# A change to a kernel

A Trainium2 kernel in Tile for eight cores. Each change is traced through the code before it is run; then its result is given, and at the end why.

## The inputs

From the reference program:

~~~python
kernel_name = 'mk_adj_resnorm_d2_adj_r2_e45fdf'
~~~

The reference program's inputs, by name, type and shape, before any split over the cores:

~~~text
x: bfloat16 [64, 128, 128]
adj: bfloat16 [64, 128, 128]
L0_gnn_widths: bfloat16 [20]
L0_gnn_offsets: bfloat16 [20]
L0_gnn_w_in2f: bfloat16 [128, 128]
L0_gnn_fw1: bfloat16 [20, 128]
L0_gnn_fb1: bfloat16 [128]
L0_gnn_fw2: bfloat16 [128, 128]
L0_gnn_fb2: bfloat16 [128]
L0_gnn_ow1: bfloat16 [128, 128]
L0_gnn_ob1: bfloat16 [128]
L0_gnn_ow2: bfloat16 [128, 128]
L0_gnn_ob2: bfloat16 [128]
L1_gnn_W: bfloat16 [128, 128]
L1_gnn_b: bfloat16 [128]
~~~

## The kernel

This version passes the check below. Lines that stand in the diff are not repeated here, as marked.

~~~python
import math
import concourse.bass as bass
import concourse.tile as tile
from concourse import mybir
F32 = mybir.dt.float32
BF16 = mybir.dt.bfloat16
I16 = mybir.dt.int16
ACT = mybir.ActivationFunctionType
ALU = mybir.AluOpType
P = 128
B = 8
NS = 7
NO = 16
R = 20
LOG2 = math.log(2.0)
# ... lines 16 to 23 stand in the diff
def kernel(tc, ins, outs):
    nc = tc.nc
    out = outs[0][:, :, :]
    ins = {k: v[tuple(slice(None) for _ in v.shape)] for k, v in ins.items()}
# ... lines 28 to 36 stand in the diff
            return ppt.tile(list(shape), dt, name=name, tag="t")
        def psh(name, shape=(P, 512), dt=F32):
            return pph.tile(list(shape), dt, name=name, tag="h")
# ... lines 40 to 50 stand in the diff
        fw2 = sb("fw2", [P, P])
        ow1 = sb("ow1", [P, P])
        ow2 = sb("ow2", [P, P])
        Wn = sb("Wn", [P, P])
        fb1 = sb("fb1", [P, 1])
        ob1 = sb("ob1", [P, 1])
        rows = sb("rows", [1, 3, P])
        sp.dma_start(out=w_in[:], in_=ins["L0_gnn_w_in2f"])
        sp.dma_start(out=fb1[:], in_=ins["L0_gnn_fb1"].unsqueeze(1))
        sp.dma_start(out=fw2[:], in_=ins["L0_gnn_fw2"])
        sp.dma_start(out=rows[:, 0, :], in_=ins["L0_gnn_fb2"].unsqueeze(0))
        sp.dma_start(out=ow1[:], in_=ins["L0_gnn_ow1"])
        sp.dma_start(out=ob1[:], in_=ins["L0_gnn_ob1"].unsqueeze(1))
        sp.dma_start(out=ow2[:], in_=ins["L0_gnn_ow2"])
        sp.dma_start(out=rows[:, 1, :], in_=ins["L0_gnn_ob2"].unsqueeze(0))
        sp.dma_start(out=Wn[:], in_=ins["L1_gnn_W"])
# ... lines 67 to 81 stand in the diff
        pool.iota(K16[:, :, 0], pattern=[[1, B * P]], base=0, channel_multiplier=0)
        c128 = sb("c128", [P, B, NS], I16)
# ... lines 84 to 138 stand in the diff
                                     op0=ALU.is_lt, op1=ALU.mult)
            for b in range(4 * h, 4 * h + 4):
                dve.max(out=K8[:, b, :], in_=K32[:, b * P:(b + 1) * P])
# ... lines 142 to 157 stand in the diff
                pe.matmul(psD[0:120, (g - g0) * P:(g - g0 + 1) * P], lhsT=dx[:, g, :, :].rearrange("p r u -> p (r u)"),
                          rhs=ident[:], start=True, stop=True)
            act.activation(FT[:, g0:g1, :].rearrange("p g n -> p (g n)"), psD[0:120, 0:(g1 - g0) * P],
                           ACT.Derivative_Erf, bias=nbias[:], scale=scl[:])
# ... lines 162 to 167 stand in the diff
                          in1=c128[:].unsqueeze(2).to_broadcast([P, B, 2, NS]), op=ALU.subtract)
        snw = sb("snw", [P, B, NS], F32)
        snr = sn[:].rearrange("p (b s) -> p b s", s=NS)
        dve.scalar_tensor_tensor(out=snw[:], in0=d8[:, 0:56].rearrange("p (b s) -> p b s", s=NS), scalar=0.0,
# ... lines 172 to 300 stand in the diff
                for s in range(s0, s1):
                    q = b * NS + s
                    pe.matmul(pH[:, (s - s0) * P:(s - s0 + 1) * P], lhsT=fw1_bd[:, q % 6, :], rhs=FT[:, q // 6, :],
                              start=True, stop=True)
# ... lines 305 to 312 stand in the diff
                else:
# ... lines 314 to 439 stand in the diff
                pe.matmul(psN[:, b * P:(b + 1) * P], lhsT=A[:, 4 * h + b, :], rhs=DG[:, 4 * h + b, :], start=True, stop=True)
# ... lines 441 to 455 stand in the diff
~~~

## The check

Each version is built for the chip and then run in the instruction-level simulator with its race detector on. The run must end, and the outputs must be finite and agree with the reference within bounds. A version can fail by a data race, a semaphore race, a deadlock, NaN or inf, wrong values, a read of memory that it has not written, or a refusal by the build. The simulator fills memory that was never written with NaN and refuses most reads of bytes that still belong to an earlier tile. Tile gives a tile its slot at its first write; tiles of one tag take their slots in the order in which the code first writes them, while other ready work may be reordered; a deadlock over slots is found when the kernel is built.

## Change 1, to the kernel above

~~~diff
--- before.py
+++ after.py
@@ -16,8 +16,8 @@
 SQ = math.sqrt(math.pi) / 2
 EPS = 1e-5
 CORES = [list(range(8))]
-CHUNKS = ((0, 4), (4, 6), (6, 8))
-POOL_YW = (3, 4, 5, 6, 7)
+NC_ = 4
+POOL_YW = (2, 3, 4, 5, 6, 7)
 def input_shard_spec():
     s = (("core_a", "core_b", "hbm"), None, None)
     return {"x": s, "adj": s}
@@ -28,9 +28,9 @@
     pe, act, dve, pool, sp = nc.tensor, nc.scalar, nc.vector, nc.gpsimd, nc.sync
     with tc.sbuf_pool(name="const", bufs=1) as cp, \
          tc.sbuf_pool(name="work", bufs=3) as wp, \
-         tc.psum_pool(name="psA", bufs=1) as ppa, \
+         tc.psum_pool(name="psA", bufs=2) as ppa, \
          tc.psum_pool(name="psH", bufs=3) as pph, \
-         tc.psum_pool(name="psT", bufs=2) as ppt:
+         tc.psum_pool(name="psT", bufs=3) as ppt:
         def sb(name, shape, dt=BF16):
             return cp.tile(shape, dt, name=name)
         def pst(name, shape=(P, 512), dt=F32):
@@ -40,11 +40,11 @@
         A = sb("A", [P, B, P])
         X = sb("X", [P, B, P])
         adj = ins["adj"].rearrange("b i j -> i b j")
+        prm = sb("prm", [R, P + 2])
         sp.dma_start(out=A[:, 0:4, :], in_=adj[:, 0:4, :])
         act.dma_start(out=A[:, 4:8, :], in_=adj[:, 4:8, :])
-        prm = sb("prm", [R, P + 2])
         sp.dma_start(out=prm[:, 0:P], in_=ins["L0_gnn_fw1"])
-        act.dma_start(out=prm[:, P:P + 1], in_=ins["L0_gnn_widths"].unsqueeze(1))
+        sp.dma_start(out=prm[:, P:P + 1], in_=ins["L0_gnn_widths"].unsqueeze(1))
         sp.dma_start(out=prm[:, P + 1:P + 2], in_=ins["L0_gnn_offsets"].unsqueeze(1))
         act.dma_start(out=X[:], in_=ins["x"].rearrange("b i c -> i b c"))
         w_in = sb("w_in", [P, P])
@@ -67,15 +67,25 @@
         sp.dma_start(out=rows[:, 2, :], in_=ins["L1_gnn_b"].unsqueeze(0))
         ones = sb("ones", [P, P])
         ident = sb("ident", [P, P])
-        pool.memset(ones[:], 1.0)
+        halfpi = sb("halfpi", [P, 1], F32)
+        zc = sb("zc", [P, 1], F32)
+        epsc = sb("epsc", [P, 1], F32)
+        mhalf = sb("mhalf", [P, 4], F32)
+        nl = sb("nl", [P, 2, P])
+        sel6 = sb("sel6", [R, 6 * 121])
+        d8 = sb("d8", [P, 60])
+        hi = float(-0.69140625)
+        dve.memset(ones[:], 1.0)
+        dve.memset(halfpi[:], math.pi / 2)
+        dve.memset(zc[:], 0.0)
+        dve.memset(epsc[:], EPS)
+        dve.memset(mhalf[:], -0.5)
+        dve.memset(sel6[:], 0.0)
+        dve.memset(nl[:, 0, :], hi)
+        dve.memset(nl[:, 1, :], -LOG2 - hi)
+        dve.memset(d8[:], 0.0)
         pool.affine_select(out=ident[:], in_=ones[:], pattern=[[-1, P]], compare_op=ALU.is_equal,
                            fill=0.0, base=0, channel_multiplier=1)
-        selR = sb("selR", [R, R, 6])
-        pool.affine_select(out=selR[:], in_=ones[0:R, 0:120].rearrange("p (r u) -> p r u", u=6),
-                           pattern=[[-1, R], [0, 6]], compare_op=ALU.is_equal, fill=0.0, base=0, channel_multiplier=1)
-        selU = sb("selU", [6, R, 6])
-        pool.affine_select(out=selU[:], in_=ones[0:6, 0:120].rearrange("p (r u) -> p r u", u=6),
-                           pattern=[[0, R], [-1, 6]], compare_op=ALU.is_equal, fill=0.0, base=0, channel_multiplier=1)
         K32 = sb("K32", [P, B * P], F32)
         K16 = K32[:].bitcast(I16).rearrange("p (n t) -> p n t", t=2)
         KHI = K32[:].bitcast(BF16).rearrange("p (n t) -> p n t", t=2)
@@ -84,55 +94,48 @@
         pool.iota(c128[:], pattern=[[P, B], [0, NS]], base=0, channel_multiplier=0)
         iotaS = sb("iotaS", [P, P, NS])
         pool.iota(iotaS[:], pattern=[[1, P], [0, NS]], base=0, channel_multiplier=0, allow_small_or_imprecise_dtypes=True)
-        halfpi = sb("halfpi", [P, 1], F32)
-        pool.memset(halfpi[:], math.pi / 2)
-        zc = sb("zc", [P, 1], F32)
-        pool.memset(zc[:], 0.0)
-        nl = sb("nl", [P, 2, P])
-        hi = float(-0.69140625)
-        pool.memset(nl[:, 0, :], hi)
-        pool.memset(nl[:, 1, :], -LOG2 - hi)
-        epsc = sb("epsc", [P, 1], F32)
-        pool.memset(epsc[:], EPS)
-        mhalf = sb("mhalf", [P, 4], F32)
-        pool.memset(mhalf[:], -0.5)
         tri = sb("tri", [P, P])
         pool.affine_select(out=tri[:], in_=ones[:], pattern=[[1, P]], compare_op=ALU.is_gt,
                            fill=0.0, base=0, channel_multiplier=-1)
+        iota8 = sb("iota8", [P, 2, 8], F32)
+        pool.iota(iota8[:], pattern=[[0, 2], [1, 8]], base=0, channel_multiplier=0, allow_small_or_imprecise_dtypes=True)
+        vals = sb("vals", [P, NO, 4])
+        pool.iota(vals[:, :, 3], pattern=[[0, NO]], base=1, channel_multiplier=1, allow_small_or_imprecise_dtypes=True)
         iotaO = sb("iotaO", [P, P, NO])
         pool.iota(iotaO[:], pattern=[[1, P], [0, NO]], base=0, channel_multiplier=0, allow_small_or_imprecise_dtypes=True)
-        iota8 = sb("iota8", [P, 2, 8], F32)
-        pool.iota(iota8[:], pattern=[[0, 2], [1, 8]], base=0, channel_multiplier=0, allow_small_or_imprecise_dtypes=True)
+        jcolx = sb("jcolx", [P, B, P], I16)
+        pool.iota(jcolx[:], pattern=[[P, B], [0, P]], base=1, channel_multiplier=1)
         iota = sb("iota", [P, B * P], I16)
         pool.iota(iota[:], pattern=[[1, B * P]], base=0, channel_multiplier=0)
-        vals = sb("vals", [P, NO, 4])
-        pool.iota(vals[:, :, 3], pattern=[[0, NO]], base=1, channel_multiplier=1, allow_small_or_imprecise_dtypes=True)
-        jcolx = sb("jcolx", [P, B, P], I16)
-        pool.iota(jcolx[:], pattern=[[P, B], [0, P]], base=1, channel_multiplier=1)
+        selR = sb("selR", [R, R, 6])
+        dve.tensor_copy(out=selR[:], in_=ident[0:R, 0:R].unsqueeze(2).to_broadcast([R, R, 6]))
+        dve.tensor_copy(
+            out=sel6[:].rearrange("p (a b) -> p a b", b=121)[:, :, 0:120].rearrange("p a (r u) -> p a r u", u=6)[:, :, :, 0],
+            in_=ident[0:R, 0:R].unsqueeze(1).to_broadcast([R, 6, R]))
+        psBD = [psh(f"psBD{k}") for k in range(2)]
         psP = pst("psP")
-        pe.matmul(psP[0:120, 0:P + 2], lhsT=selR[:].rearrange("p r u -> p (r u)"), rhs=prm[:], start=True, stop=False)
-        pe.matmul(psP[0:120, P + 2:P + 8], lhsT=selU[:].rearrange("p r u -> p (r u)"), rhs=ident[0:6, 0:6],
-                  start=False, stop=True)
-        mk = sb("mk", [120, 6], F32)
+        pe.matmul(psP[0:120, 0:2], lhsT=selR[:].rearrange("p r u -> p (r u)"), rhs=prm[:, P:P + 2], start=True, stop=True)
+        for u in range(6):
+            pe.matmul(psBD[u // 3][0:120, (u % 3) * P:(u % 3 + 1) * P], lhsT=sel6[:, u * 120:(u + 1) * 120],
+                      rhs=prm[:, 0:P], start=True, stop=True)
         scl = sb("scl", [120, 1], F32)
         nbias = sb("nbias", [120, 1], F32)
         fw1_bd = sb("fw1_bd", [120, 6, P])
-        dve.tensor_copy(out=mk[:], in_=psP[0:120, P + 2:P + 8])
-        dve.reciprocal(scl[:], psP[0:120, P:P + 1])
-        dve.tensor_scalar(out=scl[:], in0=scl[:], scalar1=math.sqrt(0.5), scalar2=None, op0=ALU.mult)
-        dve.scalar_tensor_tensor(out=nbias[:], in0=psP[0:120, P + 1:P + 2], scalar=-1.0, in1=scl[:], op0=ALU.mult, op1=ALU.mult)
-        dve.tensor_tensor(out=fw1_bd[:], in0=psP[0:120, 0:P].unsqueeze(1).to_broadcast([120, 6, P]),
-                          in1=mk[:].unsqueeze(2).to_broadcast([120, 6, P]), op=ALU.mult)
         act.preload_act_table(ACT.Sin)
         AT = sb("AT", [P, B, P])
         ATf = AT[:].rearrange("p b i -> p (b i)")
-        psT = psh("psT", (P, B, P), BF16)
         K8 = sb("K8", [P, B, 8], F32)
-        SG = sb("SG", [P, B, P])
+        psT = pst("psT", (P, B, P), BF16)
         for h in range(2):
             for b in range(4 * h, 4 * h + 4):
                 pe.transpose(psT[:, b, :], A[:, b, :], ident[:])
             act.copy(out=AT[:, 4 * h:4 * h + 4, :], in_=psT[:, 4 * h:4 * h + 4, :])
+        for k in range(2):
+            dve.tensor_copy(out=fw1_bd[:, 3 * k:3 * k + 3, :].rearrange("p u g -> p (u g)"), in_=psBD[k][0:120, 0:3 * P])
+        dve.reciprocal(scl[:], psP[0:120, 0:1])
+        dve.tensor_scalar(out=scl[:], in0=scl[:], scalar1=math.sqrt(0.5), scalar2=None, op0=ALU.mult)
+        dve.scalar_tensor_tensor(out=nbias[:], in0=psP[0:120, 1:2], scalar=-1.0, in1=scl[:], op0=ALU.mult, op1=ALU.mult)
+        m5 = sb("m5", [P, B, P])
         for h in range(2):
             sl = slice(512 * h, 512 * h + 512)
             dve.scalar_tensor_tensor(out=KHI[:, sl, 1], in0=ATf[:, sl], scalar=5.0, in1=ATf[:, sl],
@@ -142,16 +145,17 @@
         K8f = K8[:].rearrange("p b s -> p (b s)")
         K8h = K8f.bitcast(BF16).rearrange("p (b s t) -> p b s t", s=8, t=2)
         K8l = K8f.bitcast(I16).rearrange("p (b s t) -> p b s t", s=8, t=2)
-        d8 = sb("d8", [P, 60])
-        dve.memset(d8[:], 0.0)
-        dve.tensor_copy(out=d8[:, 0:56].rearrange("p (b s) -> p b s", s=NS), in_=K8h[:, :, 0:NS, 1])
+        dve.tensor_scalar(out=d8[:, 0:56].rearrange("p (b s) -> p b s", s=NS), in0=K8h[:, :, 0:NS, 1], scalar1=0.0,
+                          scalar2=None, op0=ALU.max)
         dx = sb("dx", [P, 10, R, 6])
         dve.tensor_copy(out=dx[:], in_=d8[:].rearrange("p (g u) -> p g u", u=6).unsqueeze(2).to_broadcast([P, 10, R, 6]))
         sn = sb("sn", [P, 56], F32)
         act.activation(sn[:], d8[:, 0:56], ACT.Sin, bias=halfpi[:], scale=-math.pi / 10)
+        dve.tensor_scalar(out=m5[:], in0=AT[:], scalar1=5.0, scalar2=0.0, op0=ALU.min, op1=ALU.max)
+        YR = sb("YR", [P, B, 2, P])
+        act.activation(YR[:, :, 1, :], m5[:], ACT.Sin, bias=halfpi[:], scale=-math.pi / 10)
         FT = sb("FT", [120, 10, P])
         F0 = sb("F0", [120, 1])
-        act.activation(F0[:], zc[0:120, :], ACT.Derivative_Erf, bias=nbias[:], scale=scl[:])
         def radial(g0, g1):
             psD = psh("psD")
             for g in range(g0, g1):
@@ -162,6 +166,17 @@
         radial(0, 4)
         radial(4, 8)
         radial(8, 10)
+        act.activation(F0[:], zc[0:120, :], ACT.Derivative_Erf, bias=nbias[:], scale=scl[:])
+        psX = pst("psX", (P, B, P), BF16)
+        for b in range(B):
+            pe.transpose(psX[:, b, :], X[:, b, :], ident[:])
+        XT = sb("XT", [P, B, P])
+        act.copy(out=XT[:], in_=psX[:])
+        for h in range(2):
+            psY = pst("psY")
+            for b in range(4):
+                pe.matmul(psY[:, b * P:(b + 1) * P], lhsT=XT[:, 4 * h + b, :], rhs=w_in[:], start=True, stop=True)
+            act.copy(out=YR[:, 4 * h:4 * h + 4, 0, :], in_=psY[:].rearrange("p (b f) -> p b f", f=P))
         w2 = sb("w2", [P, B, 2, NS])
         idx2 = sb("idx2", [P, B, 2, NS])
         dve.tensor_tensor(out=idx2[:], in0=K8l[:, :, 0:NS, 0].unsqueeze(2).to_broadcast([P, B, 2, NS]),
@@ -172,129 +187,45 @@
                                  in1=snr, op0=ALU.is_gt, op1=ALU.mult)
         dve.tensor_tensor(out=w2[:], in0=snw[:].unsqueeze(2).to_broadcast([P, B, 2, NS]),
                           in1=snr.unsqueeze(2).to_broadcast([P, B, 2, NS]), op=ALU.mult)
-        KO = sb("KO", [P, B, P], F32)
-        for b in range(B):
-            dve.scalar_tensor_tensor(out=KO[:, b, :], in0=K32[:, b * P:(b + 1) * P], scalar=K8[:, b, 7:8],
-                                     in1=K32[:, b * P:(b + 1) * P], op0=ALU.is_lt, op1=ALU.mult)
-        O8 = sb("O8", [P, NO], F32)
-        dve.max(out=O8[:, 0:8], in_=K8[:, :, 7])
-        dve.max(out=O8[:, 8:16], in_=KO[:].rearrange("p b i -> p (b i)"))
-        O16 = O8[:].bitcast(I16).rearrange("p (s t) -> p s t", t=2)
-        OHI = O8[:].bitcast(BF16).rearrange("p (s t) -> p s t", t=2)
-        ov = sb("ov", [P, NO], F32)
-        cnt = sb("cnt", [P, 2], F32)
-        cntb = sb("cntb", [P, 2])
-        for k in range(2):
-            dve.tensor_scalar(out=ov[:, 8 * k:8 * k + 8], in0=OHI[:, 8 * k:8 * k + 8, 1], scalar1=0.0, scalar2=0.0,
-                              op0=ALU.is_gt, op1=ALU.add, accum_out=cnt[:, k:k + 1])
-        dve.tensor_copy(out=cntb[:], in_=cnt[:])
-        cb = sb("cb", [P, NO], I16)
-        dve.tensor_single_scalar(out=cb[:], in_=O16[:, :, 0], scalar=896, op=ALU.bitwise_and)
-        dve.tensor_copy(out=vals[:, :, 0], in_=OHI[:, :, 1])
-        dve.tensor_copy(out=vals[:, :, 2], in_=cb[:])
-        dve.tensor_tensor(out=vals[:, :, 1], in0=O16[:, :, 0], in1=cb[:], op=ALU.subtract)
-        psS = pst("psS")
-        pe.matmul(psS[:, 0:1], lhsT=tri[:], rhs=cntb[:, 0:1], start=True, stop=False)
-        pe.matmul(psS[:, 0:1], lhsT=tri[:], rhs=cntb[:, 1:2], start=False, stop=False)
-        pe.matmul(psS[:, 1:2], lhsT=tri[:], rhs=cntb[:, 0:1], start=False, stop=False)
-        pe.matmul(psS[:, 1:2], lhsT=tri[:], rhs=cntb[:, 1:2], start=False, stop=False)
-        pe.matmul(psS[:, 1:2], lhsT=ident[:], rhs=cntb[:, 0:1], start=False, stop=True)
-        big = sb("big", [P, 2, 8], F32)
-        pos = sb("pos", [P, 2, 8], F32)
-        posb = sb("posb", [P, NO])
-        dve.tensor_scalar(out=big[:].rearrange("p k s -> p (k s)"), in0=ov[:], scalar1=-1000.0, scalar2=1000.0,
-                          op0=ALU.mult, op1=ALU.add)
-        dve.tensor_tensor(out=big[:], in0=big[:], in1=iota8[:], op=ALU.add)
-        dve.tensor_tensor(out=posb[:].rearrange("p (k s) -> p k s", s=8), in0=psS[:, 0:2].unsqueeze(2).to_broadcast([P, 2, 8]),
-                          in1=big[:], op=ALU.add)
-        PS = sb("PS", [P, P, NO])
-        dve.tensor_tensor(out=PS[:], in0=iotaO[:], in1=posb[:].unsqueeze(1).to_broadcast([P, P, NO]), op=ALU.is_equal)
-        psV = pst("psV")
-        for s in range(NO):
-            pe.matmul(psV[:, 0:4], lhsT=PS[:, :, s], rhs=vals[:, s, :], start=(s == 0), stop=(s == NO - 1))
-        ovc = sb("ovc", [P, 5], F32)
-        ovb = sb("ovb", [P, 4])
-        dve.tensor_copy(out=ovc[:, 0:4], in_=psV[:, 0:4])
-        dve.tensor_copy(out=ovb[:], in_=psV[:, 0:4])
-        dve.tensor_tensor(out=ovc[:, 4:5], in0=ovc[:, 1:2], in1=ovc[:, 2:3], op=ALU.add)
-        psJ = pst("psJ")
-        pe.matmul(psJ[:, 0:P], lhsT=ovb[:, 2:3].to_broadcast([P, P]), rhs=ident[:], start=True, stop=False)
-        pe.matmul(psJ[:, 0:P], lhsT=ovb[:, 3:4].to_broadcast([P, P]), rhs=ident[:], start=False, stop=True)
-        jrow = sb("jrow", [P, P], I16)
-        dve.tensor_copy(out=jrow[:], in_=psJ[:, 0:P])
-        OHJ = sb("OHJ", [P, B, P])
-        dve.tensor_tensor(out=OHJ[:], in0=jcolx[:], in1=jrow[:].unsqueeze(1).to_broadcast([P, B, P]), op=ALU.is_equal)
         fb1f = sb("fb1f", [P, 1], F32)
         ob1f = sb("ob1f", [P, 1], F32)
         pool.tensor_copy(out=fb1f[:], in_=fb1[:])
         pool.tensor_copy(out=ob1f[:], in_=ob1[:])
+        crow = sb("crow", [1, P])
         psC = pst("psC")
-        pe.matmul(psC[:, 0:P], lhsT=nl[:, 0, :], rhs=fw2[:], start=True, stop=False)
-        pe.matmul(psC[:, 0:P], lhsT=nl[:, 1, :], rhs=fw2[:], start=False, stop=False)
-        pe.matmul(psC[:, 0:P], lhsT=ones[0:1, :], rhs=rows[:, 0, :], start=False, stop=True)
-        CW = sb("CW", [P, 2, P])
-        act.copy(out=CW[:, 0, :], in_=psC[:, 0:P])
-        psX = pst("psX", (P, B, P), BF16)
-        for b in range(B):
-            pe.transpose(psX[:, b, :], X[:, b, :], ident[:])
-        XT = sb("XT", [P, B, P])
-        act.copy(out=XT[:], in_=psX[:])
-        YR = sb("YR", [P, B, 2, P])
-        for h in range(2):
-            psY = pst("psY")
-            for b in range(4):
-                pe.matmul(psY[:, b * P:(b + 1) * P], lhsT=XT[:, 4 * h + b, :], rhs=w_in[:], start=True, stop=True)
-            act.copy(out=YR[:, 4 * h:4 * h + 4, 0, :], in_=psY[:].rearrange("p (b f) -> p b f", f=P))
-        m5 = sb("m5", [P, B, P])
-        dve.tensor_scalar(out=m5[:], in0=AT[:], scalar1=5.0, scalar2=0.0, op0=ALU.min, op1=ALU.max)
-        M = sb("M", [P, B, P])
-        dve.tensor_scalar(out=M[:], in0=AT[:], scalar1=0.0, scalar2=None, op0=ALU.is_equal)
-        SR = sb("SR", [P, B, P])
-        act.activation(SR[:], m5[:], ACT.Sin, bias=halfpi[:], scale=-math.pi / 10)
-        dve.tensor_tensor(out=YR[:, :, 1, :], in0=SR[:], in1=SR[:], op=ALU.mult)
+        pe.matmul(psC[0:1, 0:P], lhsT=nl[:, 0, 0:1], rhs=fw2[:], start=True, stop=False)
+        pe.matmul(psC[0:1, 0:P], lhsT=nl[:, 1, 0:1], rhs=fw2[:], start=False, stop=False)
+        pe.matmul(psC[0:1, 0:P], lhsT=ones[0:1, 0:1], rhs=rows[:, 0, :], start=False, stop=True)
+        act.copy(out=crow[:], in_=psC[0:1, 0:P])
         psZ = pst("psZ")
         pe.matmul(psZ[:, 0:1], lhsT=fw1_bd[:, 0, :], rhs=F0[:], start=True, stop=True)
         S0 = sb("S0", [P, 1])
         act.activation(S0[:], psZ[:, 0:1], ACT.Softplus, bias=fb1f[:], scale=SQ)
-        psZ2 = pst("psZ2")
-        pe.matmul(psZ2[:, 0:P], lhsT=S0[:, 0:1].to_broadcast([P, P]), rhs=fw2[:], start=True, stop=True)
-        act.copy(out=CW[:, 1, :], in_=psZ2[:, 0:P])
-        psN1 = pst("psN1")
-        for b in range(B):
-            pe.matmul(psN1[:, b:b + 1], lhsT=AT[:, b, :], rhs=ones[:, 0:1], start=True, stop=True)
-        rn = sb("rn", [P, B], F32)
-        dve.reciprocal(rn[:], psN1[:, 0:B])
-        DG = sb("DG", [P, B, P])
-        AN = sb("AN", [P, B, P])
-        WT = sb("WT", [P, P])
+        CW = sb("CW", [P, P])
+        YC = sb("YC", [P, B, P])
+        M = sb("M", [P, B, P])
         YW = sb("YW", [P, len(POOL_YW), NS, P])
-        for n, b in enumerate(POOL_YW):
-            pool.tensor_tensor(out=YW[:, n, :, :], in0=YR[:, b, 0:1, :].to_broadcast([P, NS, P]),
+        def weigh_y(b):
+            pool.tensor_tensor(out=YW[:, POOL_YW.index(b), :, :], in0=YR[:, b, 0:1, :].to_broadcast([P, NS, P]),
                                in1=w2[:, b, 0, :].unsqueeze(2).to_broadcast([P, NS, P]), op=ALU.mult)
-            if n == 0:
-                YC = sb("YC", [P, B, 2, P])
-                pool.tensor_tensor(out=YC[:], in0=YR[:, :, 0:1, :].to_broadcast([P, B, 2, P]),
-                                   in1=CW[:].unsqueeze(1).to_broadcast([P, B, 2, P]), op=ALU.mult)
-            if n == 1:
-                pool.tensor_tensor(out=DG[:], in0=ident[:].unsqueeze(1).to_broadcast([P, B, P]),
-                                   in1=rn[:].unsqueeze(2).to_broadcast([P, B, P]), op=ALU.mult)
-        psA = [ppa.tile([P, 512], F32, name=f"psA{c}") for c in range(len(CHUNKS))]
-        chunk_of = {b: (c, b - lo) for c, (lo, hi_) in enumerate(CHUNKS) for b in range(lo, hi_)}
+        for b in POOL_YW[:2]:
+            weigh_y(b)
         OH = sb("OH", [P, B, P, NS])
-        def agg(b):
-            c, k = chunk_of[b]
-            return psA[c][:, k * P:(k + 1) * P], k == 0
-        def main(b):
-            dve.tensor_tensor(out=OH[:, b, :, :].rearrange("p (i t) s -> p i (t s)", t=2),
-                              in0=iotaS[:].rearrange("p (i t) s -> p i (t s)", t=2),
+        psA = [None] * NC_
+        def onehot(b):
+            o = OH[:, b, :, :].rearrange("p (i t) s -> p i (t s)", t=2)
+            dve.tensor_tensor(out=o, in0=iotaS[:].rearrange("p (i t) s -> p i (t s)", t=2),
                               in1=idx2[:, b, :, :].rearrange("p t s -> p (t s)").unsqueeze(1).to_broadcast([P, 64, 2 * NS]),
                               op=ALU.is_equal)
             if b not in POOL_YW:
-                o = OH[:, b, :, :].rearrange("p (i t) s -> p i (t s)", t=2)
                 dve.tensor_tensor(out=o, in0=o,
                                   in1=w2[:, b, :, :].rearrange("p t s -> p (t s)").unsqueeze(1).to_broadcast([P, 64, 2 * NS]),
                                   op=ALU.mult)
-            pa, first = agg(b)
+        def main(b):
+            c, k = b // 2, b % 2
+            if k == 0:
+                psA[c] = ppa.tile([P, 512], F32, name="psA", tag="a")
+            pa = psA[c][:, k * P:(k + 1) * P]
             for s0, s1 in ((0, 4), (4, NS)):
                 n = s1 - s0
                 pH = psh("pH")
@@ -305,8 +236,10 @@
                 S = wp.tile([P, 512], BF16, name="S")
                 act.activation(S[:, 0:n * P], pH[:, 0:n * P], ACT.Softplus, bias=fb1f[:], scale=SQ)
                 pW = psh("pW")
+                pe.matmul(pW[:, 0:n * P], lhsT=ones[0:1, :], rhs=crow[:].unsqueeze(1).to_broadcast([1, n, P]),
+                          start=True, stop=False)
                 for s in range(n):
-                    pe.matmul(pW[:, s * P:(s + 1) * P], lhsT=S[:, s * P:(s + 1) * P], rhs=fw2[:], start=True, stop=True)
+                    pe.matmul(pW[:, s * P:(s + 1) * P], lhsT=S[:, s * P:(s + 1) * P], rhs=fw2[:], start=False, stop=(s == n - 1))
                 Z = wp.tile([P, 4, P], BF16, name="Z")
                 if b in POOL_YW:
                     yy = YW[:, POOL_YW.index(b), s0:s1, :]
@@ -314,126 +247,201 @@
                     yy = YR[:, b, 0:1, :].to_broadcast([P, n, P])
                 dve.tensor_tensor(out=Z[:, 0:n, :], in0=pW[:, 0:n * P].rearrange("p (s f) -> p s f", f=P), in1=yy, op=ALU.mult)
                 for s in range(n):
-                    pe.matmul(pa, lhsT=Z[:, s, :], rhs=OH[:, b, :, s0 + s], start=(first and s0 + s == 0), stop=False)
-            pe.matmul(pa, lhsT=YC[:, b, 0, :], rhs=YR[:, b, 1, :], start=False, stop=False)
-            pe.matmul(pa, lhsT=YC[:, b, 1, :], rhs=M[:, b, :], start=False, stop=False)
+                    pe.matmul(pa, lhsT=Z[:, s, :], rhs=OH[:, b, :, s0 + s], start=(k == 0 and s0 + s == 0), stop=False)
+            pe.matmul(pa, lhsT=YC[:, b, :], rhs=M[:, b, :], start=False, stop=False)
+        KO = sb("KO", [P, B, P], F32)
+        O8 = sb("O8", [P, NO], F32)
+        ov = sb("ov", [P, NO], F32)
+        cnt = sb("cnt", [P, 2], F32)
+        cntb = sb("cntb", [P, 2])
+        cb = sb("cb", [P, NO], I16)
+        big = sb("big", [P, 2, 8], F32)
+        posb = sb("posb", [P, NO])
+        PS = sb("PS", [P, P, NO])
+        ovc = sb("ovc", [P, 5], F32)
+        ovb = sb("ovb", [P, 4])
+        jrow = sb("jrow", [P, P], I16)
+        OHJ = sb("OHJ", [P, B, P])
         ZO = sb("ZO", [P, P])
         OHI2 = sb("OHI2", [P, B * P])
         wov = sb("wov", [P, 1], F32)
-        rg = sb("rg", [P, P])
-        def overflow():
-            dxo = sb("dxo", [P, R])
+        sg = sb("sg", [P, P])
+        sco = sb("sco", [R, 1], F32)
+        nbo = sb("nbo", [R, 1], F32)
+        dxo = sb("dxo", [P, R])
+        FO = sb("FO", [R, P])
+        So = sb("So", [P, P])
+        YG = sb("YG", [P, P])
+        def overflow_find():
+            for b in range(B):
+                dve.scalar_tensor_tensor(out=KO[:, b, :], in0=K32[:, b * P:(b + 1) * P], scalar=K8[:, b, 7:8],
+                                         in1=K32[:, b * P:(b + 1) * P], op0=ALU.is_lt, op1=ALU.mult)
+            dve.max(out=O8[:, 0:8], in_=K8[:, :, 7])
+            dve.max(out=O8[:, 8:16], in_=KO[:].rearrange("p b i -> p (b i)"))
+            O16 = O8[:].bitcast(I16).rearrange("p (s t) -> p s t", t=2)
+            OHI = O8[:].bitcast(BF16).rearrange("p (s t) -> p s t", t=2)
+            for k in range(2):
+                dve.tensor_scalar(out=ov[:, 8 * k:8 * k + 8], in0=OHI[:, 8 * k:8 * k + 8, 1], scalar1=0.0, scalar2=0.0,
+                                  op0=ALU.is_gt, op1=ALU.add, accum_out=cnt[:, k:k + 1])
+            dve.tensor_copy(out=cntb[:], in_=cnt[:])
+            dve.tensor_single_scalar(out=cb[:], in_=O16[:, :, 0], scalar=896, op=ALU.bitwise_and)
+            dve.tensor_copy(out=vals[:, :, 0], in_=OHI[:, :, 1])
+            dve.tensor_copy(out=vals[:, :, 2], in_=cb[:])
+            dve.tensor_tensor(out=vals[:, :, 1], in0=O16[:, :, 0], in1=cb[:], op=ALU.subtract)
+            psS = pst("psS")
+            pe.matmul(psS[:, 0:1], lhsT=tri[:], rhs=cntb[:, 0:1], start=True, stop=False)
+            pe.matmul(psS[:, 0:1], lhsT=tri[:], rhs=cntb[:, 1:2], start=False, stop=False)
+            pe.matmul(psS[:, 1:2], lhsT=tri[:], rhs=cntb[:, 0:1], start=False, stop=False)
+            pe.matmul(psS[:, 1:2], lhsT=tri[:], rhs=cntb[:, 1:2], start=False, stop=False)
+            pe.matmul(psS[:, 1:2], lhsT=ident[:], rhs=cntb[:, 0:1], start=False, stop=True)
+            dve.tensor_scalar(out=big[:].rearrange("p k s -> p (k s)"), in0=ov[:], scalar1=-1000.0, scalar2=1000.0,
+                              op0=ALU.mult, op1=ALU.add)
+            dve.tensor_tensor(out=big[:], in0=big[:], in1=iota8[:], op=ALU.add)
+            dve.tensor_tensor(out=posb[:].rearrange("p (k s) -> p k s", s=8),
+                              in0=psS[:, 0:2].unsqueeze(2).to_broadcast([P, 2, 8]), in1=big[:], op=ALU.add)
+            dve.tensor_tensor(out=PS[:], in0=iotaO[:], in1=posb[:].unsqueeze(1).to_broadcast([P, P, NO]), op=ALU.is_equal)
+            psV = pst("psV")
+            for s in range(NO):
+                pe.matmul(psV[:, 0:4], lhsT=PS[:, :, s], rhs=vals[:, s, :], start=(s == 0), stop=(s == NO - 1))
+            dve.tensor_copy(out=ovc[:, 0:4], in_=psV[:, 0:4])
+            dve.tensor_copy(out=ovb[:], in_=psV[:, 0:4])
+            dve.tensor_tensor(out=ovc[:, 4:5], in0=ovc[:, 1:2], in1=ovc[:, 2:3], op=ALU.add)
             dve.tensor_copy(out=dxo[:], in_=ovc[:, 0:1].to_broadcast([P, R]))
+            psJ = pst("psJ")
+            pe.matmul(psJ[:, 0:P], lhsT=ovb[:, 2:3].to_broadcast([P, P]), rhs=ident[:], start=True, stop=False)
+            pe.matmul(psJ[:, 0:P], lhsT=ovb[:, 3:4].to_broadcast([P, P]), rhs=ident[:], start=False, stop=True)
+            dve.tensor_copy(out=jrow[:], in_=psJ[:, 0:P])
+            dve.tensor_tensor(out=OHJ[:], in0=jcolx[:], in1=jrow[:].unsqueeze(1).to_broadcast([P, B, P]), op=ALU.is_equal)
+        def overflow_use():
             psF = pst("psF")
             pe.matmul(psF[0:R, 0:P], lhsT=dxo[:], rhs=ident[:], start=True, stop=True)
-            FO = sb("FO", [R, P])
             act.activation(FO[:], psF[0:R, 0:P], ACT.Derivative_Erf, bias=nbo[:], scale=sco[:])
             pHo = psh("pHo")
             pe.matmul(pHo[:, 0:P], lhsT=prm[:, 0:P], rhs=FO[:], start=True, stop=True)
-            So = sb("So", [P, P])
             act.activation(So[:], pHo[:, 0:P], ACT.Softplus, bias=fb1f[:], scale=SQ)
             psG = pst("psG")
             for b in range(B):
                 pe.matmul(psG[:, 0:2 * P], lhsT=OHJ[:, b, :], rhs=YR[:, b, :, :].rearrange("p t f -> p (t f)"),
                           start=(b == 0), stop=(b == B - 1))
-            YG = sb("YG", [P, P])
             act.copy(out=YG[:], in_=psG[:, 0:P])
-            dve.scalar_tensor_tensor(out=rg[:], in0=psG[:, P:2 * P], scalar=1.0, in1=iota[:, 0:P], op0=ALU.mult, op1=ALU.bypass) \
-                if False else None
-            dve.scalar_tensor_tensor(out=rg[:], in0=iota[:, 0:P], scalar=ovc[:, 1:2], in1=psG[:, P:2 * P],
+            dve.scalar_tensor_tensor(out=sg[:], in0=iota[:, 0:P], scalar=ovc[:, 1:2], in1=psG[:, P:2 * P],
                                      op0=ALU.is_equal, op1=ALU.mult, accum_out=wov[:])
+            dve.tensor_tensor(out=wov[:], in0=wov[:], in1=wov[:], op=ALU.mult)
             dve.tensor_scalar(out=OHI2[:], in0=iota[:], scalar1=ovc[:, 4:5], scalar2=wov[:], op0=ALU.is_equal, op1=ALU.mult)
             pWo = psh("pWo")
-            pe.matmul(pWo[:, 0:P], lhsT=So[:], rhs=fw2[:], start=True, stop=True)
+            pe.matmul(pWo[:, 0:P], lhsT=ones[0:1, :], rhs=crow[:], start=True, stop=False)
+            pe.matmul(pWo[:, 0:P], lhsT=So[:], rhs=fw2[:], start=False, stop=True)
             dve.tensor_tensor(out=ZO[:], in0=pWo[:, 0:P], in1=YG[:], op=ALU.mult)
-        def norm_stats(src, n, mid):
-            st = wp.tile([P, 4, 6], F32, name="st")
-            mv = wp.tile([P, 4, 2], F32, name="mv")
-            rs = wp.tile([P, 4], F32, name="rs")
-            for b in range(n):
+        AN = sb("AN", [P, B, P])
+        DG = sb("DG", [P, B, P])
+        WT2 = sb("WT2", [P, 2, P])
+        brow = sb("brow", [1, 2, P])
+        rn = sb("rn", [P, B], F32)
+        def norm(src, dst, mid, inner):
+            st = wp.tile([P, 2, 6], F32, name="st")
+            mv = wp.tile([P, 2, 2], F32, name="mv")
+            rs = wp.tile([P, 2], F32, name="rs")
+            for b in range(2):
                 dve.bn_stats(out=st[:, b, :], in_=src[:, b * P:(b + 1) * P])
                 dve.bn_aggr(out=mv[:, b, :], in_=st[:, b, :])
             if mid:
-                dve.tensor_scalar(out=rs[:, 0:n], in0=mv[:, 0:n, 1], scalar1=EPS, scalar2=None, op0=ALU.add)
-                pool.tensor_tensor(out=rs[:, 0:n], in0=rs[:, 0:n], in1=mhalf[:, 0:n], op=ALU.pow)
+                dve.tensor_scalar(out=rs[:], in0=mv[:, :, 1], scalar1=EPS, scalar2=None, op0=ALU.add)
+                pool.tensor_tensor(out=rs[:], in0=rs[:], in1=mhalf[:, 0:2], op=ALU.pow)
             else:
-                act.activation(rs[:, 0:n], mv[:, 0:n, 1], ACT.Sqrt, bias=epsc[:], scale=1.0)
-                dve.reciprocal(rs[:, 0:n], rs[:, 0:n])
-            return mv, rs
-        def norm(src, dst, n, mid):
-            mv, rs = norm_stats(src, n, mid)
-            nb = wp.tile([P, 4], F32, name="nb")
-            dve.scalar_tensor_tensor(out=nb[:, 0:n], in0=mv[:, 0:n, 0], scalar=-1.0, in1=rs[:, 0:n], op0=ALU.mult, op1=ALU.mult)
-            for b in range(n):
-                if b % 2:
-                    act.activation(dst[:, b, :], src[:, b * P:(b + 1) * P], ACT.Identity, bias=nb[:, b:b + 1], scale=rs[:, b:b + 1])
-                else:
-                    dve.tensor_scalar(out=dst[:, b, :], in0=src[:, b * P:(b + 1) * P], scalar1=mv[:, b, 0:1],
-                                      scalar2=rs[:, b:b + 1], op0=ALU.subtract, op1=ALU.mult)
-        OUT = [sb(f"OUT{c}", [P, hi_ - lo, P]) for c, (lo, hi_) in enumerate(CHUNKS)]
-        EV = [sb(f"EV{c}", [P, 8, (hi_ - lo) * P]) for c, (lo, hi_) in enumerate(CHUNKS)]
+                act.activation(rs[:], mv[:, :, 1], ACT.Sqrt, bias=epsc[:], scale=1.0)
+                dve.reciprocal(rs[:], rs[:])
+            nb = wp.tile([P, 1], F32, name="nb")
+            dve.scalar_tensor_tensor(out=nb[:], in0=mv[:, 1:2, 0], scalar=-1.0, in1=rs[:, 1:2], op0=ALU.mult, op1=ALU.mult)
+            dve.tensor_scalar(out=dst[:, 0, :], in0=src[:, 0:P], scalar1=mv[:, 0, 0:1], scalar2=rs[:, 0:1],
+                              op0=ALU.subtract, op1=ALU.mult)
+            act.activation(dst[:, 1, :], src[:, P:2 * P], ACT.Identity, bias=nb[:], scale=rs[:, 1:2])
+        N = 2 * P
+        OUT = [sb(f"OUT{c}", [P, 2, P]) for c in range(NC_)]
+        EV = [sb(f"EV{c}", [P, 8, N]) for c in range(NC_)]
         def tail_a(c):
-            lo, hi_ = CHUNKS[c]
-            n = hi_ - lo
-            N = n * P
-            pe.matmul(psA[c][:, 0:N], lhsT=ZO[:], rhs=OHI2[:, lo * P:hi_ * P], start=False, stop=True)
-            AG = wp.tile([P, 512], BF16, name="AG")
-            act.copy(out=AG[:, 0:N], in_=psA[c][:, 0:N])
+            lo = 2 * c
+            pe.matmul(psA[c][:, 0:N], lhsT=ZO[:], rhs=OHI2[:, lo * P:(lo + 2) * P], start=False, stop=True)
+            AG = wp.tile([P, N], BF16, name="AG")
+            act.copy(out=AG[:], in_=psA[c][:, 0:N])
             ps2 = pst("ps2")
-            pe.matmul(ps2[:, 0:N], lhsT=ow1[:], rhs=AG[:, 0:N], start=True, stop=True)
-            S2 = wp.tile([P, 512], BF16, name="S2")
-            act.activation(S2[:, 0:N], ps2[:, 0:N], ACT.Softplus, bias=ob1f[:], scale=1.0)
+            pe.matmul(ps2[:, 0:N], lhsT=ow1[:], rhs=AG[:], start=True, stop=True)
+            S2 = wp.tile([P, N], BF16, name="S2")
+            act.activation(S2[:], ps2[:, 0:N], ACT.Softplus, bias=ob1f[:], scale=1.0)
             psR = pst("psR")
-            pe.matmul(psR[:, 0:N], lhsT=ident[:], rhs=X[:, lo:hi_, :].rearrange("p b c -> p (b c)"), start=True, stop=False)
+            pe.matmul(psR[:, 0:N], lhsT=ident[:], rhs=X[:, lo:lo + 2, :].rearrange("p b c -> p (b c)"), start=True, stop=False)
             for k in range(2):
-                pe.matmul(psR[:, 0:N], lhsT=nl[:, k, :], rhs=ow2[:].unsqueeze(1).to_broadcast([P, n, P]), start=False, stop=False)
-            pe.matmul(psR[:, 0:N], lhsT=ones[0:1, :], rhs=rows[:, 1:2, :].to_broadcast([1, n, P]), start=False, stop=False)
-            for b in range(n):
-                pe.matmul(psR[:, b * P:(b + 1) * P], lhsT=S2[:, b * P:(b + 1) * P], rhs=ow2[:], start=False, stop=(b == n - 1))
+                pe.matmul(psR[:, 0:N], lhsT=nl[:, k, :], rhs=ow2[:].unsqueeze(1).to_broadcast([P, 2, P]), start=False, stop=False)
+            pe.matmul(psR[:, 0:N], lhsT=ones[0:1, :], rhs=rows[:, 1:2, :].to_broadcast([1, 2, P]), start=False, stop=False)
+            for b in range(2):
+                pe.matmul(psR[:, b * P:(b + 1) * P], lhsT=S2[:, b * P:(b + 1) * P], rhs=ow2[:], start=False, stop=(b == 1))
             return psR
         def tail_b(c, psR):
-            lo, hi_ = CHUNKS[c]
-            n = hi_ - lo
-            N = n * P
-            last = c == len(CHUNKS) - 1
-            X1 = wp.tile([P, 4, P], BF16, name="X1")
-            norm(psR, X1, n, not last)
+            lo = 2 * c
+            mid = c < NC_ - 1
+            X1 = wp.tile([P, 2, P], BF16, name="X1")
+            norm(psR, X1, mid, False)
             psG1 = pst("psG1")
-            for b in range(n):
+            for b in range(2):
                 pe.matmul(psG1[:, b * P:(b + 1) * P], lhsT=X1[:, b, :], rhs=AN[:, lo + b, :], start=True, stop=True)
-            G1 = wp.tile([P, 512], BF16, name="G1")
-            act.copy(out=G1[:, 0:N], in_=psG1[:, 0:N])
+            G1 = wp.tile([P, N], BF16, name="G1")
+            act.copy(out=G1[:], in_=psG1[:, 0:N])
             psO = pst("psO")
-            pe.matmul(psO[:, 0:N], lhsT=ones[0:1, :], rhs=rows[:, 2:3, :].to_broadcast([1, n, P]), start=True, stop=False)
-            for b in range(n):
-                pe.matmul(psO[:, b * P:(b + 1) * P], lhsT=G1[:, b * P:(b + 1) * P], rhs=WT[:], start=False, stop=(b == n - 1))
-            U = wp.tile([P, 512], F32, name="U")
-            act.activation(U[:, 0:N], psO[:, 0:N], ACT.Relu, scale=0.99)
-            V = wp.tile([P, 512], F32, name="V")
-            dve.scalar_tensor_tensor(out=V[:, 0:N], in0=psO[:, 0:N], scalar=0.01, in1=U[:, 0:N], op0=ALU.mult, op1=ALU.add)
-            R2 = wp.tile([P, 512], F32, name="R2")
-            dve.tensor_tensor(out=R2[:, 0:N], in0=V[:, 0:N], in1=X1[:, 0:n, :].rearrange("p b c -> p (b c)"), op=ALU.add)
-            norm(R2, OUT[c], n, not last)
+            psQ = pst("psQ")
+            for q, ps in ((0, psO), (1, psQ)):
+                pe.matmul(ps[:, 0:N], lhsT=ones[0:1, :], rhs=brow[:, q:q + 1, :].to_broadcast([1, 2, P]), start=True, stop=False)
+            for b in range(2):
+                for t in range(2):
+                    pe.matmul(psQ[64 * b:64 * b + 64, t * P:(t + 1) * P], lhsT=ident[:, t:P:2], rhs=X1[:, b, :],
+                              start=False, stop=False)
+            for q, ps in ((0, psO), (1, psQ)):
+                for b in range(2):
+                    for t in range(2):
+                        pe.matmul(ps[64 * b:64 * b + 64, t * P:(t + 1) * P], lhsT=G1[:, b * P + t:(b + 1) * P:2],
+                                  rhs=WT2[:, q, :], start=False, stop=(q == 0 and b == 1 and t == 1))
+            U = wp.tile([P, N], BF16, name="U")
+            act.activation(U[:], psO[:, 0:N], ACT.Relu, scale=0.99)
+            pe.matmul(psQ[:, 0:N], lhsT=ident[:], rhs=U[:], start=False, stop=True)
+            norm(psQ, OUT[c], mid, True)
             with tc.collective(replica_groups=CORES, shared_outs=[EV[c][:]], sems=1) as cc:
                 (recv,) = cc.sems
                 cc.remote_dma_broadcast_einops(EV[c][:], OUT[c][:].rearrange("p b f -> p (b f)"), remote_sem=recv,
                                                repeat="R p f -> S p R f")
                 cc.wait_inc(recv, 16, acquire=[EV[c][:]])
-            ov_ = out.rearrange("(r b) i f -> i r b f", b=B)
-            for k in range(n):
-                eng = (sp, act)[k % 2] if last else sp
-                eng.dma_start(out=ov_[:, :, lo + k, :], in_=EV[c][:, :, k * P:(k + 1) * P])
-        sco = sb("sco", [R, 1], F32)
-        nbo = sb("nbo", [R, 1], F32)
+            ov_ = out.rearrange("(r b) (h t) f -> b h r (t f)", b=B, t=2)
+            for b in range(2):
+                sp.dma_start(out=ov_[lo + b, :, :, :], in_=EV[c][64 * b:64 * b + 64, :, :])
+        onehot(0)
+        main(0)
+        overflow_find()
+        dve.tensor_scalar(out=M[:], in0=AT[:], scalar1=0.0, scalar2=None, op0=ALU.is_equal)
+        psZ2 = pst("psZ2")
+        pe.matmul(psZ2[:, 0:P], lhsT=ones[0:1, :], rhs=rows[:, 0, :], start=True, stop=False)
+        for k in range(2):
+            pe.matmul(psZ2[:, 0:P], lhsT=nl[:, k, :], rhs=fw2[:], start=False, stop=False)
+        pe.matmul(psZ2[:, 0:P], lhsT=S0[:, 0:1].to_broadcast([P, P]), rhs=fw2[:], start=False, stop=True)
+        act.copy(out=CW[:], in_=psZ2[:, 0:P])
+        dve.tensor_tensor(out=YC[:], in0=YR[:, :, 0, :], in1=CW[:].unsqueeze(1).to_broadcast([P, B, P]), op=ALU.mult)
         wf = sb("wf", [R, 1], F32)
         dve.tensor_copy(out=wf[:], in_=prm[:, P:P + 1])
         dve.reciprocal(sco[:], wf[:])
         dve.tensor_scalar(out=sco[:], in0=sco[:], scalar1=math.sqrt(0.5), scalar2=None, op0=ALU.mult)
         dve.scalar_tensor_tensor(out=nbo[:], in0=prm[:, P + 1:P + 2], scalar=-1.0, in1=sco[:], op0=ALU.mult, op1=ALU.mult)
-        main(0)
+        onehot(1)
         main(1)
+        onehot(2)
+        overflow_use()
         main(2)
-        overflow()
+        psN1 = pst("psN1")
+        for b in range(B):
+            pe.matmul(psN1[:, b:b + 1], lhsT=AT[:, b, :], rhs=ones[:, 0:1], start=True, stop=True)
+        dve.reciprocal(rn[:], psN1[:, 0:B])
+        pool.tensor_tensor(out=DG[:], in0=ident[:].unsqueeze(1).to_broadcast([P, B, P]),
+                           in1=rn[:].unsqueeze(2).to_broadcast([P, B, P]), op=ALU.mult)
+        for b in POOL_YW[2:]:
+            weigh_y(b)
+        onehot(3)
+        r0 = tail_a(0)
+        main(3)
         for h in range(2):
             psN = pst("psN")
             for b in range(4):
@@ -441,15 +449,22 @@
             act.copy(out=AN[:, 4 * h:4 * h + 4, :].rearrange("p b f -> p (b f)"), in_=psN[:])
         psWT = pst("psWT", (P, P), BF16)
         pe.transpose(psWT[:], Wn[:], ident[:])
-        act.copy(out=WT[:], in_=psWT[:])
-        main(3)
-        r0 = tail_a(0)
+        act.copy(out=WT2[:, 0, :], in_=psWT[:])
+        act.activation(WT2[:, 1, :], psWT[:], ACT.Copy, scale=0.01)
+        act.copy(out=brow[:, 0, :], in_=rows[:, 2, :])
+        act.activation(brow[:, 1, :], rows[:, 2, :], ACT.Copy, scale=0.01)
+        tail_b(0, r0)
+        onehot(4)
         main(4)
-        tail_b(0, r0)
+        r1 = tail_a(1)
+        onehot(5)
         main(5)
-        r1 = tail_a(1)
+        tail_b(1, r1)
+        onehot(6)
         main(6)
-        tail_b(1, r1)
+        r2 = tail_a(2)
+        onehot(7)
         main(7)
-        r2 = tail_a(2)
         tail_b(2, r2)
+        r3 = tail_a(3)
+        tail_b(3, r3)
~~~

### Trace

1. The diff, hunk by hunk.
- Header: `CHUNKS` goes, `NC_ = 4` arrives, `POOL_YW` gains 2.
- PSUM pools: psA 2 slots, psH 3, psT 3.
- Loads: `prm` is declared earlier and its widths DMA moves to sp.
- Constants: memsets move to dve; `sel6` replaces `selU`; iotas are reordered.
- `fw1_bd` now comes from two `psBD` tiles (tag "h"); `psT` moves to tag "t".
- `d8` gets a max with 0; `YR[:, :, 1, :]` holds the cosine itself; `F0`, `XT` and the Y product move.
- The overflow code becomes `overflow_find` and `overflow_use`; `crow` [1, P] replaces one half of `CW`; `YC` becomes [P, B, P].
- `main` takes `psA` from tag "a" per pair, adds `crow` into `pW`, and drops one `YC` matmul.
- Tail: four chunks of two batches, a new row layout in `psQ`, `WT2`, `brow`, new output DMAs, and a new order of calls.

2. PSUM space. 2 + 3 + 3 = 8 slots. A [P, 512] F32 tile is 2048 bytes, and `psT` and `psX` at 8*128*2 = 2048 bytes are also one bank. That fills exactly the 8 banks and fits.

3. `sel6`. The write puts ones at a*121 + 6r in row r. Slice u starts at 120u, so a = u lands at column 6r + u. For u = 0 the columns are 0, 6, ..., 114; for u = 5 the positions run from 605 to 719, columns 5 to 119. Does a neighbouring block leak in? Block u-1 ends at 121u - 7, below 120u for u up to 5; block u+1 starts at 121u + 121, past 120u + 119. Block 5 ends inside 726. The memset of `sel6` precedes the copy, so the zeros have a writer. The selection is right.

4. `psBD`. Three matmuls per bank each use `start=True` on disjoint columns. Each start clears bits and not data (the Trainium skill's PSUM page), and nothing accumulates afterwards, so the data stand. Both tiles are read into `fw1_bd` before `radial` asks for more slots of "h". `psP` needs a slot beside `psT`, and three exist. Closed.

5. Constant term. Formerly `YC[:, b, 0, :]` times cos² carried the constant for all pairs. Now `crow` enters each selected pair through `pW`, the overflow pairs through `pWo`, and the zero-distance pairs through `CW`, which sums rows, both `nl` parts and S0. Is a pair lost? The three sets are the top seven per column, the overflow and `M`. Empty slots carry w2 = 0 by `op0=ALU.is_gt`. `wov` is squared after the gather, matching the unsquared `YR[:, :, 1, :]`. The arithmetic agrees.

6. `pW` flags. The bias matmul with `start=True` covers 0:n*P, then each slot adds with `start=False`. Operands are ones[0:1, :] (K = 1, M = 128) and `crow` broadcast to [1, n, P]. Legal and properly ordered on PE.

7. `psA` turnover. Two slots: c0 serves main(0) and main(1), c1 serves main(2) and main(3), c2 first appears in main(4). `tail_a(0)` reads c0 into `AG` before main(4) in the code, so slot 0 frees. c3 in main(6) follows `tail_a(1)`. For k = 1, `start` is False and the bits of columns 128:256 were cleared by k = 0's start, so the first write overwrites. No deadlock here.

8. Who writes the operands of main(0), by name, before it? The new order begins:
`onehot(0)`, `main(0)`, `overflow_find()`, then `dve.tensor_scalar(out=M[:], in0=AT[:], ...)`, `psZ2`, `act.copy(out=CW[:], ...)`, `dve.tensor_tensor(out=YC[:], in0=YR[:, :, 0, :], ...)`.
- `OH[:, 0]` is written in onehot(0); `idx2` and `w2` are written earlier; `YR[:, :, 0, :]` comes from the Y copies; `crow`, `FT`, `fw1_bd` and `fb1f` have earlier writers. `YW` is not read for b = 0.
- The last line of main's body is `pe.matmul(pa, lhsT=YC[:, b, :], rhs=M[:, b, :], start=False, stop=False)`. For b = 0 it reads `YC[:, 0, :]` and `M[:, 0, :]`.

9. Is there any earlier writer of `YC` or `M`? Before main(0) the lines are only `YC = sb("YC", [P, B, P])` and `M = sb("M", [P, B, P])`, which allocate and write nothing. The old version wrote `M` right after `m5`, and `YC` inside the Pool loop with `if n == 0`; both are deleted. The only writers left are the two dve instructions after `overflow_find()`. The matmul sits at the indentation of main's body, after the `for s0, s1` loop, so it runs in main(0) and is not deferred.

10. Could Tile order the later write ahead of that read? Dependencies are tracked from the access history as instructions are traced. The read is traced first, so the later writes of `M` and `YC` become write-after-read and must wait for it. Reordering cannot rescue it: the matmul of main(0) precedes the write on every schedule. A tile takes its slot at its first write, so at this read neither tile has been given bytes, let alone contents. This does not close; it is a read of memory that was never written.

11. main(1) onward. `YC` and `M` are complete there, so only b = 0 is hit. weigh_y(2) and weigh_y(3) precede main(2) and main(3); the rest of `POOL_YW` comes before onehot(3).

12. Overflow order. `sco` and `nbo` are written after `overflow_find()` and before `overflow_use()`, where FO first reads them. `ZO` and `OHI2` are written in `overflow_use()`, before `tail_a(0)`. `AN`, `WT2` and `brow` are written before `tail_b(0, r0)`. These reads all follow their writers.

13. Tail layout. `psQ` opens with a 128-partition `start=True` matmul over 0:256, so the 64-partition writes at 64*b find their bits set and add. Columns t of partition 64b + h hold row 2h + t, and the output view `b h r (t f)` matches. `psR`, `psG1`, `psO` and `psQ` take tag "t" in turn; `psR` is released once X1 is made, so three slots suffice.

14. Weighing. The space, flags, selection matrix, constant split and tail layout all hold. One fault stands, certain on every schedule: main(0) reads `M` and `YC` ahead of their only writes. If the bytes were merely taken as NaN it would surface as NaN, but the read of unwritten tiles is met first, probably already while the kernel is built. The forecast is a read of memory that was never written.

Verdict before the run: it reads memory that it has not written, or goes out of bounds (chance of passing: 3 in 100).

### Result

The version read memory that it had not written, or went out of bounds.

~~~text
concourse.bass_interp.WorkerFailure: Worker process crashed during simulation: 1 (exit code 1), 2 (exit code 1), 3 (exit code 1), 4 (exit code 1), 5 (exit code 1), 6 (exit code 1), 7 (exit code 1), 8 (exit code 1)
Worker 1 raised RuntimeError: Attempt to read data for sbuf tensor YC_290 (id: 56) accessed memory that's uninitialized
(The other workers' errors are in this exception's `raised`, and on stderr.)
~~~

## Why change 1 failed

Another version passed the same check. Against the failing version:

~~~diff
--- before.py
+++ after.py
@@ -397,7 +397,7 @@
                 for b in range(2):
                     for t in range(2):
                         pe.matmul(ps[64 * b:64 * b + 64, t * P:(t + 1) * P], lhsT=G1[:, b * P + t:(b + 1) * P:2],
-                                  rhs=WT2[:, q, :], start=False, stop=(q == 0 and b == 1 and t == 1))
+                                  rhs=WT2[:, q, :], start=False, stop=(q == 0 and t == 1))
             U = wp.tile([P, N], BF16, name="U")
             act.activation(U[:], psO[:, 0:N], ACT.Relu, scale=0.99)
             pe.matmul(psQ[:, 0:N], lhsT=ident[:], rhs=U[:], start=False, stop=True)
@@ -411,8 +411,6 @@
             for b in range(2):
                 sp.dma_start(out=ov_[lo + b, :, :, :], in_=EV[c][64 * b:64 * b + 64, :, :])
         onehot(0)
-        main(0)
-        overflow_find()
         dve.tensor_scalar(out=M[:], in0=AT[:], scalar1=0.0, scalar2=None, op0=ALU.is_equal)
         psZ2 = pst("psZ2")
         pe.matmul(psZ2[:, 0:P], lhsT=ones[0:1, :], rhs=rows[:, 0, :], start=True, stop=False)
@@ -421,6 +419,8 @@
         pe.matmul(psZ2[:, 0:P], lhsT=S0[:, 0:1].to_broadcast([P, P]), rhs=fw2[:], start=False, stop=True)
         act.copy(out=CW[:], in_=psZ2[:, 0:P])
         dve.tensor_tensor(out=YC[:], in0=YR[:, :, 0, :], in1=CW[:].unsqueeze(1).to_broadcast([P, B, P]), op=ALU.mult)
+        main(0)
+        overflow_find()
         wf = sb("wf", [R, 1], F32)
         dve.tensor_copy(out=wf[:], in_=prm[:, P:P + 1])
         dve.reciprocal(sco[:], wf[:])
~~~

The message names `YC`, read while uninitialized. `main(b)` ends with `pe.matmul(pa, lhsT=YC[:, b, :], rhs=M[:, b, :], start=False, stop=False)`, and the changed kernel calls `main(0)` straight after `onehot(0)`. The only write of `YC`, `dve.tensor_tensor(out=YC[:], in0=YR[:, :, 0, :], ...)`, and the only write of `M` stand after `main(0)` and `overflow_find()`. Before that the code only names both tiles with `sb(...)`. That matmul is the only reader of `YC`, and `main(0)` is the only call that stands before the write, so the failing read is the matmul of b = 0; the message itself names the tensor, not the instruction. The rule is that Tile's dependencies follow the code's order: a read written first does not wait for a later write, which must instead wait for the read.

In the passing kernel before the change, `YC` was written inside the Pool loop under `if n == 0` and `M` after `m5`, both ahead of the first `main(0)`.

The repair's first hunk sets `stop=True` on the b = 0 half of `psO` as well; the message does not concern that line, and no run shown tells whether the failing version would also have failed by it. Its second hunk takes `main(0)` and `overflow_find()` out from before the writes; its third puts them after the `YC` write. That cures the fault. On a chip the matmul would add a product of whatever bytes lie there into batch 0's columns of `psA[0]`, so the results would be harmed; not run.

The trace in hindsight. The forecast was right. Steps 8 to 10 decided it: the `YC` and `M` operands of `main(0)`, their missing earlier writers, and the order that the scheduler must keep. Step 14's "probably already while the kernel is built" is false: the message is a failure "during simulation", in the workers, on the read of `YC_290`. Step 3's finding that no neighbouring block leaks in holds; its numbers recount, with block u+1 first at 121u + 121 and the slice ending at 120u + 119. Step 10's "neither tile has been given bytes" is unsupported as a consequence, since the simulator ran and found a named, placed tensor uninitialized. The result settles the doubt in step 14 between NaN and an unwritten read. The trace named no second fault. It did not trace the `stop` of `psO`, which the failing version sets only on the b = 1 half, so step 14's statement that the flags hold went further than its checks.

To carry over. When a call to a helper is moved or its operands' producers are relocated, list every tile the helper's body reads and find a write of each that stands earlier in the code than the first call.
